# A change to a kernel

A Trainium2 kernel in raw Bass. Each change is traced through the code before it is run; then its result is given, and at the end why.

## The inputs

From the reference program:

~~~python
kernel_name = 'mk_adaln_d1_jaxref_r8_2b9be3'
~~~

The reference program's inputs, by name, type and shape:

~~~text
L0_attn_x: float32 [8, 512, 128]
L0_attn_Wq: float32 [128, 128]
L0_attn_bq: float32 [128]
L0_attn_Wk: float32 [128, 128]
L0_attn_bk: float32 [128]
L0_attn_Wv: float32 [128, 128]
L0_attn_bv: float32 [128]
L0_attn_Wp: float32 [128, 128]
L0_attn_bp: float32 [128]
L0_ffn_shared_gate: float32 [256, 128]
L0_ffn_shared_up: float32 [256, 128]
L0_ffn_shared_down: float32 [128, 256]
L0_ffn_gate_w: float32 [8, 128, 256]
L0_ffn_up_w: float32 [8, 128, 256]
L0_ffn_down_w: float32 [8, 256, 128]
L0_ffn_router_w: float32 [8, 128]
L0_ffn_routing_bias: float32 [8]
L0_c: float32 [8, 128]
L0_wmod: float32 [128, 768]
~~~

## The kernel

This version passes the check below. Parts that the changes do not touch are left out, as marked.

~~~python
from contextlib import ExitStack
import concourse.bass as bass
from concourse import mybir
ALU = mybir.AluOpType
ACT = mybir.ActivationFunctionType
AX_X = mybir.AxisListType.X
F32 = mybir.dt.float32
BF16 = mybir.dt.bfloat16
P = 128
B, T, C = 8, 512, 128
H = 16
DH = C // H
TT = T // P
HG = 4
G = H // HG
SLOTS = G * TT
E, I = 8, 256
IC = I // P
PARTS = 3
PROD = PARTS * PARTS * DH
# ... lines 21 to 29 left out
K_TOP = 2
# ... lines 31 to 36 left out
def adaln_block(nc: bass.Bass, x, Wq, bq, Wk, bk, Wv, bv, Wp, bp, sh_gate, sh_up, sh_down,
                gate_w, up_w, down_w, router_w, routing_bias, c, wmod, out):
    ctx = ExitStack()
    with ctx:
        def sb(name, shape, dt=F32):
            return ctx.enter_context(nc.sbuf_tensor(name, shape, dt))
        def psum(name, shape):
            return ctx.enter_context(nc.psum_tensor(name, shape, F32))
        def sem(name):
            return ctx.enter_context(nc.semaphore(name))
# ... lines 47 to 49 left out
        misc = psum("misc", [P, T])
        misc_bf = misc[:, :].bitcast(BF16)
        qs = [sb(f"qs{i}", [P, H, T], BF16) for i in range(2)]
        ks = [sb(f"ks{i}", [P, H, T], BF16) for i in range(2)]
# ... lines 54 to 57 left out
        scratch = [b[:].rearrange("p h t -> p (h t)") for b in pt]
# ... lines 59 to 61 left out
        ident = sb("ident", [P, P])
# ... lines 63 to 65 left out
        wT = sb("wT", [P, 4, C])
        bias_qkv = sb("bias_qkv", [P, 3])
        silu_T = sb("silu_T", [P, B])
# ... lines 69 to 80 stand in the diff
        hT = sb("hT", [P, T])
        qk_f = [sb(f"qk_f{i}", [P, T]) for i in range(2)]
        qk_r = sb("qk_r", [P, T])
        qk_parts = [sb(f"qk_parts{i}", [P, PARTS, T], BF16) for i in range(2)]
        neg_max = [sb(f"neg_max{i}", [P, HG, TT]) for i in range(2)]
        m_rows = [sb(f"m_rows{i}", [HG * TT, M_PARTS, P], BF16) for i in range(2)]
        y_strips = sb("y_strips", [P, T])
        y_rden = sb("y_rden", [P, TT, HG])
        y_tok = sb("y_tok", [P, TT, C])
        yT = sb("yT", [P, T])
        wp_ga = sb("wp_ga", [P, C])
# ... lines 92 to 97 stand in the diff
        router_bias = sb("router_bias", [P, E])
        shared_w = sb("shared_w", [P, 4, P])
        shared_down = sb("shared_down", [P, IC, C])
# ... lines 101 to 127 left out
        ln2 = sb("ln2", [P, TT, C])
# ... lines 129 to 133 left out
        earlier = sb("earlier", [P, E, E])
# ... lines 135 to 161 left out
        results = [[(odd_q, odd_k)[b // (B // 2)][:, (2 * (b % (B // 2)) + k) * T:(2 * (b % (B // 2)) + k + 1) * T]
                    .rearrange("p (t c) -> p t c", t=TT) for k in range(K_TOP)] for b in range(B)]
# ... lines 164 to 169 stand in the diff
        c_loaded = sem("c_loaded")
        consts_ready = sem("consts_ready")
# ... lines 172 to 176 left out
        rstd1_ready = sem("rstd1_ready")
        ln1_ready = sem("ln1_ready")
        first_ready = sem("first_ready")
        rest_ready = sem("rest_ready")
        parts_ready = sem("parts_ready")
        q_stored = sem("q_stored")
        k_stored = sem("k_stored")
        key_ones = [sem(f"key_ones{i}") for i in range(2)]
# ... lines 185 to 200 left out
        bp_ga_ready = sem("bp_ga_ready")
        stack_loaded = [[sem(f"stack_loaded{i}_{g}") for g in range(G)] for i in range(2)]
        misc_full = sem("misc_full")
        misc_free = sem("misc_free")
# ... lines 205 to 213 left out
        wp_ga_ready = sem("wp_ga_ready")
# ... lines 215 to 217 left out
        h2_ready = sem("h2_ready")
# ... lines 219 to 242 left out
        out_chain = sem("out_chain")
        pad_ready = sem("pad_ready")
# ... lines 245 to 264 stand in the diff
            def __init__(self, const, it=0):
                self.const, self.it = const, it
                self.n = 2 * it + const
                self.par = const % 2
                self.half = it + const // 2
            def plus(self, k):
                return Batch(self.const + k, self.it)
        def use(b, what):
            if b.const == -1:
                return BEFORE.index(what)
            if b.const == 0:
                return len(BEFORE) + FIRST.index(what)
            steady = len(BEFORE) + len(FIRST) + (b.n - 1) * len(STEADY)
            return steady + (LAST if b.const == B - 1 else STEADY).index(what)
# ... lines 279 to 282 left out
        AHEAD, B0, B1, B_LAST = Batch(-1), Batch(0), Batch(1), Batch(B - 1)
# ... lines 284 to 296 left out
        def first_part(dve, b, i, done):
            if b.const > 0:
                dve.wait_ge((q_stored, k_stored)[i], 48 * b.n)
            dve.wait_ge(misc_free, done + 1)
            dve.tensor_copy(qk_parts[i][:, 0, :], qk_f[i][:]).then_inc(first_ready, 1)
        def split_qk(eng, b, i):
            parts, f = qk_parts[i], qk_f[i]
            eng.wait_ge(first_ready, 2 * b.n + i + 1)
            if b.const > 0 or i > 0:
                eng.wait_ge(parts_ready, 2 * b.n + i)
            eng.tensor_tensor(qk_r[:], f[:], parts[:, 0, :], ALU.subtract).then_inc(rest_ready, 1)
            hold(eng, rest_ready, 4 * b.n + 2 * i + 1)
            eng.tensor_copy(parts[:, 1, :], qk_r[:]).then_inc(rest_ready, 1)
# ... lines 310 to 318 stand in the diff
        def hold(eng, sem_, value):
            eng.wait_ge(sem_, value)
            eng.sem_inc(held[eng.engine], 1)
        block = ctx.enter_context(nc.Block())
        @block.sync
        def _(sp):
# ... lines 325 to 330 left out
            sp.dma_start(bp_bc[:], bp.partition_broadcast(P)).then_inc(small_loaded, 16)
            sp.dma_start(router_nat[:], router_w).then_inc(c_loaded, 16)
            sp.dma_start(router_bias[:], routing_bias.partition_broadcast(P)).then_inc(small_loaded, 16)
# ... lines 334 to 336 left out
            def load_x(b):
                sp.wait_ge(ln1_ready, TT * b.n)
                sp.dma_start(x_in[:], x[bass.ds(b.n % B, 1)].rearrange("o (t p) c -> p (o t) c", p=P)).then_inc(x_in_loaded, 16)
            def store_parts(b, i):
                if b.const >= 2:
                    for g in range(G):
                        hold(sp, stack_loaded[b.par][g], STACK_DMAS * b.half)
                sp.wait_ge(parts_ready, 2 * b.n + i + 1)
# ... lines 345 to 365 stand in the diff
                    sp.dma_start(qs[b.par][MROW + k:MROW + k + 1, HG * g:HG * (g + 1), :].rearrange("p h (t q) -> p (h t) q", t=TT),
                                 m_rows[g % 2][:, k, :]).then_inc(m_row_loaded[g % 2], 16)
            def load_x_again(b):
                if b.const > 0:
# ... lines 370 to 378 stand in the diff
            for i in range(2):
                store_parts(B1, i)
            def body(b, first, last):
                spread_max(b, 1, use(b, "m1"))
                if not last:
                    load_stack(b.plus(1), 0)
                load_x_again(b)
                spread_max(b, 2, use(b, "m2"))
                if not last:
# ... lines 388 to 393 stand in the diff
                    spread_max(b.plus(1), 0, use(b, "m0"))
                    load_stack(b.plus(1), 3)
                    store_parts(b.plus(2), 1)
# ... lines 397 to 405 left out
            for e in range(E):
                row = sp.value_load(end_row[0:1, e:e + 1], min_val=e * REGION, max_val=e * REGION + TOKENS)
                sp.dma_start(routed_dram[bass.ds(row, P), :], pad_row[:]).then_inc(padding_written, 16)
# ... lines 409 to 411 left out
            def load_unit(u, slot, wait):
# ... lines 413 to 416 left out
                sp.dma_start(xu[slot], routed_dram[bass.ds(row, P), :]).then_inc(xu_loaded[slot], 16)
# ... lines 418 to 422 left out
            for slot in range(RING):
                sp.wait_ge(yu_sent[slot], 16 * UNITS // RING)
# ... lines 425 to 434 left out
            sp.wait_ge(k_stored, 48 * (B + 1))
        @block.gpsimd
        def _(pool):
            pool.memset(ident[:], 0.0).then_inc(setup_pool, 1)
            pool.wait_ge(setup_pool, 1)
            pool.affine_select(out=ident[:], in_=ident[:], compare_op=ALU.not_equal, fill=1.0, base=0,
# ... lines 441 to 447 stand in the diff
            pool.affine_select(out=earlier_token[:], in_=ones_bf[:], compare_op=ALU.is_gt, fill=0.0, base=0,
                               pattern=[[1, P]], channel_multiplier=-1).then_inc(consts_ready, 1)
            pool.memset(marks[:], 0.0).then_inc(consts_ready, 1)
            pool.sem_inc(rows_free, 2)
# ... lines 452 to 463 left out
                      allow_small_or_imprecise_dtypes=True).then_inc(consts_ready, 1)
            pool.affine_select(out=earlier[:], in_=ones_bf[:, 0:E * E].rearrange("p (e f) -> p e f", e=E), compare_op=ALU.is_gt,
# ... lines 466 to 478 stand in the diff
                pool.wait_ge(x_ep_loaded, 16 * (b.n + 1))
                pool.tensor_tensor(x_ep[:], x_ep[:], bp_ga[:].unsqueeze(1).to_broadcast([P, TT, C]),
# ... lines 481 to 493 stand in the diff
            def scatter(b):
                hold(pool, rows_ready, b.n + 1)
                for k in range(K_TOP):
                    for t in range(TT):
                        pool.indirect_dma_start(out=routed_dram, out_offset=bass.IndirectOffsetOnAxis(ap=row_u[:, k, t:t + 1], axis=0),
                                                in_=rec[b.par][:, k, t, :], in_offset=None).then_inc(scattered, 16)
                pool.wait_ge(scattered, BATCH_ROWS * (b.n + 1))
# ... lines 501 to 509 stand in the diff
                if not last:
                    rstd(mv1, ve1, var1_ready, rstd1, rstd1_ready, stats1_ready, b.plus(2))
                if not first:
                    rstd(mv2, ve2, var2_ready, rstd2, rstd2_ready, stats2_ready, b.plus(-1))
                if not first:
                    modulate2(b.plus(-1))
                residual(b)
                if not last:
                    split_qk(pool, b.plus(2), 0)
# ... lines 519 to 525 stand in the diff
            scatter(B_LAST)
            def send_unit(u, slot):
                hold(pool, yu_ready, u + 1)
                pool.indirect_dma_start(out=result_dram, out_offset=bass.IndirectOffsetOnAxis(ap=home_u[:, slot:slot + 1], axis=0),
                                        in_=y_u[slot], in_offset=None, bounds_check=K_TOP * TOKENS - 1,
                                        oob_is_err=False).then_inc(yu_sent[slot], 16)
# ... lines 532 to 534 left out
            for b in range(B):
                r = results[b]
                pool.wait_ge(results_loaded[b], 16 * K_TOP)
                pool.tensor_tensor(r[0], r[0], r[1], ALU.add).then_inc(results_added, 1)
        @block.scalar
        def _(act):
            act.dma_start(wmod_sb[:], wmod).then_inc(c_loaded, 16)
            act.wait_ge(misc_full, use(AHEAD, "wT") + 1)
            act.activation(wT[:].rearrange("p i c -> p (i c)"), misc[:], ACT.Copy).then_inc(misc_free, 1)
            act.wait_ge(misc_full, use(AHEAD, "c") + 1)
            act.activation(router_T[:], misc[:, B:B + E], ACT.Copy)
            act.activation(silu_T[:], misc[:, 0:B], ACT.Silu).then_inc(misc_free, 1)
            act.wait_ge(misc_full, use(AHEAD, "mod") + 1)
            act.activation(mod_T[:, 0, :], misc[:, 0:B], ACT.Identity)
            act.activation(mod_T[:, 1, :], misc[:, B:2 * B], ACT.Identity, bias=1.0).then_inc(misc_free, 1)
            act.wait_ge(misc_free, use(AHEAD, "mod") + 1)
            act.wait_ge(small_loaded, 80)
            def project_in(b, done):
                act.wait_ge(misc_full, done + 1)
                nb = b.n % B
                act.activation(hT[:], misc[:], ACT.Identity, bias=mod_T[:, 0, bass.ds(nb, 1)],
                               scale=mod_T[:, 1, bass.ds(nb, 1)]).then_inc(misc_free, 1)
            def evacuate_qk(b, i, done):
                act.wait_ge(misc_full, done + 1)
                if b.const > 0:
                    act.wait_ge(parts_ready, 2 * (b.n - 1) + i + 1)
                act.activation(qk_f[i][:], misc[:], ACT.Identity, bias=bias_qkv[:, i:i + 1]).then_inc(misc_free, 1)
            def evacuate_v(b, done):
                act.wait_ge(misc_full, done + 1)
                act.activation(vs[b.par][:, :, :, 0:DH], misc[:].rearrange("p (t h d) -> p t h d", t=TT, d=DH),
                               ACT.Copy).then_inc(misc_free, 1)
            def exponentials(b, n):
# ... lines 567 to 569 left out
                for hh in range(HG):
                    act.wait_ge(st_full, HG * quad + hh + 1)
                    act.activation(pt[n % 2][:, hh, :], score_bank(b, n, hh), ACT.Exp, scale=SCALE).then_inc(exp_done, 1)
            def evacuate_y(b, g):
                act.wait_ge(pv_done, SLOTS * b.n + TT * (g + 1))
                act.activation(y_strips[:], pv_bank[:], ACT.Copy).then_inc(y_evacuated, 1)
            def evacuate_yT(done):
                act.wait_ge(misc_full, done + 1)
                act.activation(yT[:], misc[:], ACT.Identity, bias=bias_qkv[:, 2:3]).then_inc(misc_free, 1)
            def evacuate_h2T(b, done):
                act.wait_ge(misc_full, done + 1)
                act.activation(h2T_now[:], misc[:], ACT.Copy)
                act.activation(h2T[:, bass.ds(T * b.n, T)], misc[:], ACT.Copy).then_inc(misc_free, 1)
            def exp_minus_logits(b, done):
                act.wait_ge(misc_free, done + 1)
                act.activation(probs[:], logits[:], ACT.Exp, scale=-1.0).then_inc(sig_exp, 1)
            project_in(B0, use(AHEAD, "ln1_0"))
            for i, w in enumerate("qk"):
# ... lines 588 to 607 stand in the diff
                    if n == 0 and not first:
                        evacuate_y(b.plus(-1), G - 1)
                    if n == 0 and first:
# ... lines 611 to 616 stand in the diff
                        evacuate_yT(use(b, "yT"))
                    if n == 7 and not last:
                        project_in(b.plus(2), use(b, "ln1"))
                    if n == 10 and not first:
                        evacuate_h2T(b.plus(-1), use(b, "h2T"))
                    if n == 12 and not first:
                        exp_minus_logits(b.plus(-1), use(b, "lg"))
                    if n in (4, 8, 12):
                        if n > 4 or not first:
                            act.wait_ge(misc_full, use(b, ("y3", "y0", "y1")[n // 4 - 1]) + 1)
# ... lines 627 to 630 left out
            def shared_silu(b, j):
                act.wait_ge(s_full, IC * b + j + 1)
                if b >= 1:
                    act.wait_ge(s_act, IC * (b - 1) + j + 1)
                act.activation(silu_s[:, j, :], mx_bank[j][:, 0, :], ACT.Silu).then_inc(s_silu, 1)
            act.wait_ge(misc_full, use(B_LAST, "y2") + 1)
            evacuate_y(B_LAST, G - 1)
            shared_silu(0, 0)
            shared_silu(0, 1)
            evacuate_yT(use(B_LAST, "yT_last"))
            shared_silu(1, 0)
# ... lines 642 to 651 stand in the diff
            def unit_xT(u, slot):
                act.wait_ge(xuT_full, u + 1)
                act.activation(xuT[slot % 2], mx_bank[0][:, slot % 2, 0:P], ACT.Copy).then_inc(xuT_ready, 1)
            def unit_silu(u, slot, wait):
# ... lines 656 to 658 left out
                act.activation(silu_u[slot % 2], st_bank[slot % 2][:, 0:I], ACT.Silu).then_inc(silu_ready, 1)
            def unit_y(u, slot, turn, wait):
                act.wait_ge(yu_full, u + 1)
                if wait:
                    act.wait_ge(yu_sent[slot], 16 * turn)
                act.activation(y_u[slot], (pv_bank, misc)[slot % 2][:, 0:C], ACT.Copy, scale=w_u[slot]).then_inc(yu_ready, 1)
# ... lines 665 to 679 left out
                    unit_step(RING * it + k, k, it)
            for i in range(UNITS - RING, UNITS + 2):
# ... lines 682 to 687 stand in the diff
            dve.tensor_scalar(w_neg, w_nat[:], 0.0, None, ALU.is_lt).then_inc(setup_dve, 1)
            dve.wait_ge(setup_dve, 2)
# ... lines 690 to 716 left out
            def maxima(b, g, hh, halves=(0, 1)):
                for half in halves:
                    fill = 2 * HG * (G * b.n + g) + 2 * hh + half
                    dve.wait_ge(mx_full, fill + 1)
                    dve.tensor_reduce(neg_max[g % 2][:, hh, 2 * half:2 * half + 2], mx_bank[half][:], AX_X, ALU.max,
                                      negate=True).then_inc(mx_free, 1)
            def split_max(b, g, done):
                rows, nm = m_rows[g % 2], misc[0:HG * TT, 0:P]
                dve.wait_ge(misc_full, done + 1)
                if b.const > 0 or g >= 2:
                    dve.wait_ge(m_row_loaded[g % 2], ROW_DMAS * (2 * b.n + g // 2))
                dve.tensor_copy(rows[:, 0, :], nm).then_inc(m_chain, 1)
                dve.wait_ge(m_chain, G * b.n + g + 1)
                dve.tensor_tensor(rows[:, 1, :], nm, rows[:, 0, :], ALU.subtract).then_inc(misc_free, 1)
            def normalise_y(b, g, done):
                y = misc[:].rearrange("p (t s d) -> p t s d", t=TT, d=32)
                dve.wait_ge(misc_full, done + 1)
                dve.reciprocal(y_rden[:], y[:, :, :, DH]).then_inc(rden_ready, 1)
                dve.wait_ge(rden_ready, G * b.n + g + 1)
                dve.tensor_tensor(y_tok[:, :, g * 32:(g + 1) * 32].rearrange("p t (s d) -> p t s d", d=DH),
                                  y[:, :, :, 0:DH], y_rden[:].unsqueeze(3).to_broadcast([P, TT, HG, DH]),
                                  ALU.mult).then_inc(misc_free, 1)
            def residual_sum(b, done):
                dve.wait_ge(xres_ready, b.n + 1)
                dve.wait_ge(misc_full, done + 1)
                dve.tensor_tensor(x1[:, bass.ds(TT * b.n, TT), :], misc[:].rearrange("p (t c) -> p t c", t=TT), x_ep[:],
                                  ALU.add).then_inc(misc_free, 1)
                hold(dve, misc_free, done + 1)
            def add_router_bias(b, done):
                dve.wait_ge(misc_full, done + 1)
                dve.tensor_tensor(logits[:], misc[:, 0:TT * E].rearrange("p (t e) -> p t e", t=TT),
                                  router_bias[:].unsqueeze(1).to_broadcast([P, TT, E]), ALU.add).then_inc(misc_free, 1)
# ... lines 749 to 760 left out
            def choose(b):
                step = 2 + 2 * TT
                link(dve.tensor_copy(top_ef[:], top_e[:, :, 0:K_TOP]), b, step + 1, wait=False)
# ... lines 764 to 766 left out
                for k in range(K_TOP):
                    dve.tensor_tensor(rec[b.par][:, k, :, C], top_p[:, :, k], p_rsum[:], ALU.mult).then_inc(weights_ready, 1)
# ... lines 769 to 771 left out
                dve.tensor_tensor(marks[:, 0:TT, :], chosen[:, 0], chosen[:, 1], ALU.add).then_inc(marks_ready, 1)
            def assign_rows(b, done):
                now, nxt = next_row[b.par], next_row[1 - b.par]
                dve.wait_ge(misc_full, done + 1)
                dve.tensor_tensor(place[:], misc[:, 0:TT * E].rearrange("p (t e) -> p t e", t=TT),
                                  now[:].unsqueeze(1).to_broadcast([P, TT, E]), ALU.add).then_inc(rank_chain, 1)
                dve.tensor_tensor(nxt[:], now[:], misc[:, TT * E:(TT + 1) * E], ALU.add).then_inc(misc_free, 1)
                dve.wait_ge(rank_chain, 3 * b.n + 1)
                dve.tensor_tensor(picked[:], chosen[:], place[:].unsqueeze(1).to_broadcast([P, K_TOP, TT, E]),
                                  ALU.mult).then_inc(rank_chain, 1)
                dve.wait_ge(rank_chain, 3 * b.n + 2)
                dve.tensor_reduce(row_f[:], picked[:], AX_X, ALU.add).then_inc(rank_chain, 1)
# ... lines 784 to 791 stand in the diff
                dve.scalar_tensor_tensor(gate_rows, gate_rows, -1.0, gate_rows, ALU.mult, ALU.max).then_inc(gate_chain, 1)
                dve.wait_ge(gate_chain, 3)
                dve.tensor_scalar(gate_rows, gate_rows, 0.25, None, ALU.max).then_inc(gate_chain, 1)
                dve.wait_ge(gate_chain, 4)
# ... lines 796 to 808 stand in the diff
            split_max(B0, 0, use(AHEAD, "m0"))
            maxima(B0, 1, 0, (1,))
            for i, w in enumerate("qk"):
                first_part(dve, B1, i, use(AHEAD, w + "_1"))
            for hh in range(1, HG):
                maxima(B0, 1, hh)
            def body(b, first, last):
                for n in range(SLOTS):
# ... lines 817 to 822 left out
                    if n == 2 and not first:
                        normalise_y(b.plus(-1), G - 1, use(b, "y3"))
# ... lines 825 to 830 stand in the diff
                        layer_norm2(b.plus(-1))
                    if n in (6, 11, 13):
# ... lines 833 to 849 left out
            def shared_act(b, j):
                dve.wait_ge(s_silu, IC * b + j + 1)
                if b >= 2:
                    dve.wait_ge(s_down, b - 1)
# ... lines 854 to 860 stand in the diff
                                  gb_bc[:, b:b + 1, :].to_broadcast([P, TT, C]), ALU.mult).then_inc(s_gated, 1)
                dve.wait_ge(s_gated, b + 1)
                dve.tensor_tensor(x1[:, TT * b:TT * (b + 1), :], x1[:, TT * b:TT * (b + 1), :], gated, ALU.add).then_inc(s_out, 1)
# ... lines 864 to 868 left out
            def region_tables():
                used = next_row[B % 2]
                dve.wait_ge(misc_free, use(B_LAST, "rank_last") + 1)
# ... lines 872 to 900 left out
            shared_act(1, 1)
            shared_sum(0)
            layer_norm2(B_LAST)
            shared_act(2, 0)
# ... lines 905 to 918 stand in the diff
            shared_act(5, 1)
            shared_sum(4)
            shared_act(6, 0)
            unit_tables()
            shared_act(6, 1)
# ... lines 924 to 931 stand in the diff
                    dve.wait_ge(yu_sent[slot], 16 * turn)
                dve.tensor_copy(w_u[slot], xu[slot][:, C:C + 1])
                dve.tensor_copy(home_u[:, slot:slot + 1], xu[slot][:, C + 1:C + 2]).then_inc(xu_read, 1)
            def unit_act(u, slot, wait):
# ... lines 936 to 938 left out
                dve.tensor_tensor(act_u[slot % WRING], silu_u[slot % 2], st_bank[slot % 2][:, I:2 * I], ALU.mult).then_inc(act_ready, 1)
            def experts_of(turn):
                return dve.value_load(turn_experts[0:1, bass.ds(turn, 1)], min_val=0, max_val=E ** RING - 1)
            def unit_weights(u, slot, experts, wait):
                shift = E.bit_length() - 1
                first = dve.snap(dve.to_reg(((experts >> (shift * slot)) & (E - 1)) * (2 * I)), min_val=0, max_val=(E - 1) * 2 * I)
                if wait:
                    dve.wait_ge(gu_full, u - WRING + 1)
                dve.tensor_copy(w_unit[slot % WRING], gate_up[:].rearrange("p e i -> p (e i)")[:, bass.ds(first, 2 * I)]).then_inc(w_ready, 1)
# ... lines 948 to 955 left out
            dve.wait_ge(routed_loaded, 64)
            dve.wait_ge(tables_ready, 3)
# ... lines 958 to 963 stand in the diff
                unit_step(i, i, 0, experts, wait_act=i >= WRING, reuse_rows=i + 2 >= RING, reuse_w=i + 2 >= WRING)
            with dve.Fori(1, UNITS // RING - 1) as it:
# ... lines 966 to 971 left out
            for b in range(B):
# ... lines 973 to 975 left out
                dve.tensor_tensor(r, r, gb_bc[:, b:b + 1, :].to_broadcast([P, TT, C]), ALU.mult).then_inc(out_chain, 1)
                dve.wait_ge(out_chain, b + 1)
                dve.tensor_tensor(xb, xb, r, ALU.add).then_inc(out_ready, 1)
        @block.tensor
        def _(pe):
# ... lines 981 to 984 left out
            def free(done):
                pe.wait_ge(misc_free, done)
            pe.wait_ge(consts_ready, 2)
            pe.wait_ge(setup_dve, 7)
            transposes(lambda i: w_nat[:, i, :]).then_inc(misc_full, 1)
# ... lines 990 to 992 left out
            pe.transpose(misc[:, B:B + E], router_nat[:], ident[0:E, 0:E]).then_inc(misc_full, 1)
# ... lines 994 to 997 left out
            last.then_inc(misc_full, 1)
            def ln1_T(b, done):
                free(done)
                pe.wait_ge(ln1_ready, TT * (b.n + 1))
                transposes(lambda t: ln1[:, t, :]).then_inc(misc_full, 1)
            def project(i, done):
                free(done)
                pe.matmul(misc[:], wT[:, i, :], hT[:], start=True, stop=True).then_inc(misc_full, 1)
# ... lines 1006 to 1032 left out
            def router_logits(done):
                free(done)
                for t in range(TT):
                    last = pe.matmul(misc[:, t * E:(t + 1) * E], h2T_now[:, t * P:(t + 1) * P], router_T[:],
                                     start=True, stop=True)
                last.then_inc(misc_full, 1)
            def ranks(b, done):
                free(done)
                pe.wait_ge(marks_ready, b.n + 1)
                pe.matmul(misc[:, 0:(TT + 1) * E], earlier_token[:], marks[:].rearrange("p t e -> p (t e)"), start=True, stop=True)
                for t in range(TT):
                    last = pe.matmul(misc[:, (t + 1) * E:(TT + 1) * E], ones_bf[:],
                                     marks[:, t:t + 1, :].to_broadcast([P, TT - t, E]), start=False, stop=True,
                                     skip_group_check=True)
                last.then_inc(misc_full, 1)
            def max_scores(b, g, hh, half):
                h = HG * g + hh
                fill = 2 * HG * (G * b.n + g) + 2 * hh + half
                if b.const > 0 or g > 0 or hh > 0:
                    pe.wait_ge(mx_free, fill - 1)
# ... lines 1053 to 1057 left out
            def scores(b, n, hh):
                h, j = HG * (n // TT) + hh, n % TT
                fill = HG * (SLOTS * b.n + n) + hh
                if wide(b, n) and hh == 2 and n == SLOTS // 2:
                    pe.wait_ge(mx_free, 2 * HG * G * B)
                elif wide(b, n):
                    pe.wait_ge(exp_done, fill - HG + 1 + (n == SLOTS // 2 and hh < 2) * 2)
                elif b.const > 0 or n > 0 or hh >= 2:
                    pe.wait_ge(exp_done, fill - 1)
                pe.matmul(score_bank(b, n, hh), ks[b.par][0:STACK, h, j * P:(j + 1) * P], qs[b.par][0:STACK, h, :],
                          start=True, stop=True).then_inc(st_full, 1)
            def products(b, n):
                g, j = n // TT, n % TT
                quad = SLOTS * b.n + n
                pe.wait_ge(exp_done, HG * (quad + 1))
                if j == 0 and (b.const > 0 or g > 0):
                    pe.wait_ge(y_evacuated, G * b.n + g)
                for hh in range(HG):
                    last = pe.matmul(pv_bank[32 * hh:32 * (hh + 1), :], vs[b.par][:, j, HG * g + hh, :], pt[n % 2][:, hh, :],
                                     start=(j == 0), stop=(j == TT - 1))
                last.then_inc(pv_done, 1)
            ln1_T(B0, use(AHEAD, "ln1_0"))
# ... lines 1080 to 1087 stand in the diff
                free(done)
                pe.wait_ge(shared_loaded, 48)
# ... lines 1090 to 1102 stand in the diff
                    pe.wait_ge(stack_loaded[0][g], STACK_DMAS)
                max_scores(B0, g, hh, half)
                if fill == 1:
                    project(1, use(AHEAD, "k_1"))
                if fill == 2:
# ... lines 1108 to 1119 stand in the diff
                if n == 2 and not first:
# ... lines 1121 to 1126 stand in the diff
                    y_T(b, 0, use(b, "y0"))
                if n == 7 and not last:
# ... lines 1129 to 1141 left out
            def body(b, first, last):
                for n in range(SLOTS):
# ... lines 1144 to 1148 left out
                    if j == 0 and ahead:
                        pe.wait_ge(stack_loaded[ahead_b.par][ahead_g], STACK_DMAS * (ahead_b.half + 1))
# ... lines 1151 to 1170 left out
            def shared_up(b, j):
                if b >= 1:
                    pe.wait_ge(s_act, IC * (b - 1) + j + 1)
                for which in range(2):
                    last = pe.matmul(mx_bank[j][:, which, :], shared_w[:, IC * which + j, :], h2T[:, T * b:T * (b + 1)],
                                     start=True, stop=True)
                last.then_inc(s_full, 1)
# ... lines 1178 to 1187 left out
            pe.wait_ge(exp_done, HG * SLOTS * B)
# ... lines 1189 to 1192 left out
            shared_up(1, 0)
            project_out(B_LAST, use(B_LAST, "out_last"))
            shared_up(1, 1)
            shared_dn(0)
# ... lines 1197 to 1211 stand in the diff
                shared_dn(b - 1)
            def experts_of(turn):
                return pe.value_load(turn_experts[0:1, bass.ds(turn, 1)], min_val=0, max_val=E ** RING - 1)
# ... lines 1215 to 1217 left out
            def unit_T(u, slot, turn):
                pe.wait_ge(xu_loaded[slot], 16 * (turn + 1))
                pe.transpose(mx_bank[0][:, slot % 2, 0:P], xu[slot][:, 0:C], ident[:]).then_inc(xuT_full, 1)
            def unit_up(u, slot, wait):
# ... lines 1222 to 1229 left out
            def unit_dn(u, slot, start, wait):
# ... lines 1231 to 1279 left out
        args.append(nc.dram_tensor(name, a.shape, mybir.dt.from_np(a.dtype), kind="ExternalInput").ap())
# ... lines 1281 to 1283 left out
~~~

## The check

Each version is built for the chip and then run in the instruction-level simulator with its race detector on. The run must end, and the outputs must be finite and agree with the reference within bounds. A version can fail by a data race, a semaphore race, a deadlock, NaN or inf, wrong values, a read of memory that it has not written, or a refusal by the build. The simulator fills memory that was never written with NaN and refuses most reads of bytes that still belong to an earlier tile. The race detector takes semaphore waits and drains, with what follows from them, as order. Queue order serves between TensorE's matmuls and transposes, except in the row-tile case below; on another engine it does not order a compute instruction's write after an earlier compute instruction's read, whatever the distance. It also counts as data races, when nothing orders them, two engines on one PSUM bank and 32-partition quadrant, reads included; two matmuls from different row tiles of one tiling mode into one bank and quadrant; and two Pool instructions in which different Q7 cores both read or both write the same 16 partitions, the cores being counted from each operand's start partition. A wait on an engine's compute instruction covers its earlier compute instructions. Most reads of SBUF or PSUM bytes last written under another tensor's name are refused, padding included.

## Change 1, to the kernel above

~~~diff
--- before.py
+++ after.py
@@ -69,12 +69,8 @@
         wmod_sb = sb("wmod_sb", [P, 6 * C])
         mod_T = sb("mod_T", [P, 2, B])
         bp_bc = sb("bp_bc", [P, C])
-        mod_bc = sb("mod_bc", [P, B, 4, C])
-        ga_bc, sb_bc, cb_bc, gb_bc = (mod_bc[:, :, k, :] for k in range(4))
-        batch_row = scratch[1][0:B, 0:B * P].rearrange("p (b q) -> p b q", q=P)
-        mod_rows = scratch[1][0:B, B * P:B * P + 4 * C].rearrange("p (k c) -> p k c", c=C)
-        gate_sign = scratch[1][0:B, B * P + 4 * C:B * P + 6 * C].rearrange("p (k c) -> p k c", c=C)
-        gate_rows = mod_rows[:, 0:4:3, :]
+        gb_bc = sb("gb_bc", [P, B, C])
+        mod_now = [sb(f"mod_now{i}", [P, 3, C]) for i in range(2)]
         x_in = sb("x_in", [P, TT, C])
         x_ep = sb("x_ep", [P, TT, C])
         ln1 = sb("ln1", [P, TT, C])
@@ -92,6 +88,9 @@
         bp_ga = sb("bp_ga", [P, C])
         c_nat = sb("c_nat", [B, C])
         h2T = sb("h2T", [P, B * T])
+        mod_rows = h2T[0:B, 0:4 * C].rearrange("p (k c) -> p k c", c=C)
+        gate_sign = h2T[0:B, 4 * C:6 * C].rearrange("p (k c) -> p k c", c=C)
+        gate_rows = mod_rows[:, 0:4:3, :]
         h2T_now = sb("h2T_now", [P, T])
         router_nat = sb("router_nat", [E, C])
         router_T = sb("router_T", [P, E])
@@ -164,6 +163,8 @@
         q_dram = [nc.dram_tensor(f"q_parts{i}", (DH, PARTS, H, T), BF16).ap() for i in range(2)]
         routed_dram = nc.dram_tensor("routed", (E * REGION + P, REC), F32).ap()
         result_dram = nc.dram_tensor("results", (K_TOP * TOKENS, C), F32).ap()
+        mod_dram = nc.dram_tensor("mod_rows", (B, 3, C), F32).ap()
+        gb_dram = nc.dram_tensor("gb_rows", (B, C), F32).ap()
         k_dram = [nc.dram_tensor(f"k_parts{i}", (PARTS, DH, H, T), BF16).ap() for i in range(2)]
         w_loaded = sem("w_loaded")
         small_loaded = sem("small_loaded")
@@ -245,20 +246,20 @@
         stats1_chain = sem("stats1_chain")
         stats2_chain = sem("stats2_chain")
         v_cleared = [sem(f"v_cleared{i}") for i in range(2)]
-        bc_ready = sem("bc_ready")
-        batch_row_ready = sem("batch_row_ready")
+        mod_stored = sem("mod_stored")
+        mod_loaded = [sem(f"mod_loaded{i}") for i in range(2)]
+        gb_loaded = sem("gb_loaded")
         gate_chain = sem("gate_chain")
         gates_ready = sem("gates_ready")
         held = {e: sem(f"held_{n}") for n, e in (("sp", nc.sync.engine), ("pool", nc.gpsimd.engine), ("dve", nc.vector.engine),
                                                  ("pe", nc.tensor.engine))}
-        BEFORE = ["wT", "c", "mod", "ln1_0", "q_0", "k_0", "v_0", "rows", "ln1_1", "q_1", "k_1", "shared1", "shared2",
-                  "bc0", "bc1", "bc2", "bc3", "m0", "bc4", "bc5", "bc6", "bc7"]
+        BEFORE = ["wT", "c", "mod", "ln1_0", "q_0", "k_0", "v_0", "ln1_1", "q_1", "k_1", "shared1", "shared2", "m0"]
         AT_SLOT = [["v"], ["m1"], ["y3"], ["yT"], ["out"], ["m2"], ["y0"], ["ln1"], ["q"], ["m3"], ["h2T"], ["y1"],
                    ["lg", "m0"], ["y2"], ["k"], ["rank"]]
         STEADY = [u for slot in AT_SLOT for u in slot]
         OF_BEFORE = ("y3", "yT", "out", "h2T", "lg", "rank")
         OF_AFTER = ("v", "ln1", "q", "k", "m0")
-        FIRST = [u for u in STEADY if u not in OF_BEFORE]
+        FIRST = [u for n, slot in enumerate(AT_SLOT) for u in slot + ["rows"] * (n == 3) if u not in OF_BEFORE]
         LAST = [u for u in STEADY if u not in OF_AFTER]
         LAST += [u + "_last" for u in OF_BEFORE]
         class Batch:
@@ -310,9 +311,9 @@
             eng.wait_ge(rest_ready, 4 * b.n + 2 * i + 2)
             eng.tensor_tensor(parts[:, 2, :], qk_r[:], parts[:, 1, :], ALU.subtract).then_inc(parts_ready, 1)
         two_ones = 1.0 + 0x3F80 * 2.0 ** -23
-        def fill_fixed(eng, i):
+        def fill_keys(eng, i):
             eng.memset(ks[i][ONES0:ONES0 + 32].rearrange("p h t -> p (h t)").bitcast(F32), two_ones).then_inc(key_ones[i], 1)
-            eng.wait_ge(key_ones[i], 1)
+        def fill_values(eng, i):
             eng.memset(vs[i][:], 0.0).then_inc(v_cleared[i], 1)
             eng.wait_ge(v_cleared[i], 1)
             eng.memset(vs[i][:, :, :, DH], 1.0).then_inc(v_ready[i], 1)
@@ -345,21 +346,37 @@
                 dram, stored = ((q_dram[b.par].rearrange("d i h t -> i d h t"), q_stored), (k_dram[b.par], k_stored))[i]
                 for j in range(PARTS):
                     sp.dma_start(dram[j].rearrange("d h t -> h d t"), qk_parts[i][:, j, :]).then_inc(stored, 16)
-            def load_stack(b, g):
+            def load_q_stack(b, g):
                 if b.const >= 2:
                     hold(sp, pv_done, SLOTS * (b.n - 1))
                 elif g == 0:
                     sp.wait_ge(key_ones[b.par], 1)
                 sp.wait_ge(q_stored, 48 * (b.n + 1))
-                heads = slice(HG * g, HG * (g + 1))
                 for j in range(PARTS):
                     r = j * PARTS * DH
-                    sp.dma_start(qs[b.par][r:r + PARTS * DH, heads, :], q_dram[b.par].rearrange("d i h t -> (d i) h t")[:, heads, :]
+                    sp.dma_start(qs[b.par][r:r + PARTS * DH, HG * g:HG * (g + 1), :],
+                                 q_dram[b.par].rearrange("d i h t -> (d i) h t")[:, HG * g:HG * (g + 1), :]
                                  ).then_inc(stack_loaded[b.par][g], 16)
+            def load_stack(b, g):
+                load_q_stack(b, g)
                 sp.wait_ge(k_stored, 48 * (b.n + 1))
                 for i in range(PARTS):
-                    sp.dma_start(ks[b.par][i:PROD:PARTS, heads, :], k_dram[b.par].rearrange("j d h t -> (j d) h t")[:, heads, :]
+                    sp.dma_start(ks[b.par][i:PROD:PARTS, HG * g:HG * (g + 1), :],
+                                 k_dram[b.par].rearrange("j d h t -> (j d) h t")[:, HG * g:HG * (g + 1), :]
                                  ).then_inc(stack_loaded[b.par][g], 16)
+            def store_modulation():
+                sp.wait_ge(gates_ready, 1)
+                sp.dma_start(mod_dram, mod_rows[:, 0:3, :]).then_inc(mod_stored, 16)
+                sp.dma_start(gb_dram, mod_rows[:, 3, :]).then_inc(mod_stored, 16)
+            def load_modulation(b):
+                if b.const == 0:
+                    sp.wait_ge(mod_stored, 32)
+                if b.const >= 2:
+                    sp.wait_ge(wp_ga_ready, b.n - 1)
+                    sp.wait_ge(bp_ga_ready, b.n - 1)
+                    sp.wait_ge(h2_ready, K_TOP * (b.n - 1))
+                sp.dma_start(mod_now[b.par][:].rearrange("p k c -> p (k c)"),
+                             mod_dram[b.n].rearrange("k c -> (k c)").partition_broadcast(P)).then_inc(mod_loaded[b.par], 16)
             def spread_max(b, g, done):
                 sp.wait_ge(misc_free, done + 1)
                 for k in range(M_PARTS):
@@ -370,9 +387,9 @@
                     sp.wait_ge(stats2_ready, TT * b.n)
                 sp.dma_start(x_ep[:], x[bass.ds(b.n, 1)].rearrange("o (t p) c -> p (o t) c", p=P)).then_inc(x_ep_loaded, 16)
             load_x(B1)
-            for i in range(2):
-                store_parts(B0, i)
-            for g in range(G):
+            store_parts(B0, 0)
+            load_q_stack(B0, 0)
+            for g in range(1, G):
                 load_stack(B0, g)
             load_x(B1.plus(1))
             spread_max(B0, 0, use(AHEAD, "m0"))
@@ -388,6 +405,14 @@
                     load_stack(b.plus(1), 1)
                     load_x(b.plus(3))
                 spread_max(b, 3, use(b, "m3"))
+                if first:
+                    store_modulation()
+                    load_modulation(b)
+                if not last:
+                    load_modulation(b.plus(1))
+                if b.const == 3:
+                    sp.dma_start(gb_bc[:].rearrange("p b c -> p (b c)"), gb_dram.rearrange("b c -> (b c)").partition_broadcast(P)
+                                 ).then_inc(gb_loaded, 16)
                 if not last:
                     load_stack(b.plus(1), 2)
                     store_parts(b.plus(2), 0)
@@ -441,7 +466,6 @@
                                pattern=[[-1, P]], channel_multiplier=1).then_inc(consts_ready, 1)
             pool.wait_ge(consts_ready, 1)
             pool.tensor_copy(ident_bf[:], ident[:]).then_inc(consts_ready, 1)
-            pool.tensor_copy(batch_row, ident[0:B, 0:B].unsqueeze(2).to_broadcast([B, B, P])).then_inc(batch_row_ready, 1)
             pool.memset(minus_half[:], -0.5).then_inc(setup_pool, 1)
             pool.memset(ones_bf[:], 1.0).then_inc(setup_pool, 1)
             pool.wait_ge(setup_pool, 3)
@@ -466,13 +490,15 @@
                                fill=0.0, base=0, pattern=[[1, E], [-1, E]], channel_multiplier=0).then_inc(consts_ready, 1)
             pool.iota(home[:], pattern=[[TOKENS, K_TOP], [P, TT]], base=0, channel_multiplier=1,
                       allow_small_or_imprecise_dtypes=True).then_inc(setup_pool, 1)
+            fill_values(pool, 0)
             def rstd(mv, ve, ve_ready, out_, ready, stats_ready, b):
                 hold(pool, stats_ready, TT * (b.n + 1))
                 pool.tensor_scalar(ve[:], mv[:, :, 1], EPS, None, ALU.add).then_inc(ve_ready, 1)
                 pool.wait_ge(ve_ready, b.n + 1)
                 pool.tensor_tensor(out_[:], ve[:], minus_half[:], ALU.pow).then_inc(ready, 1)
             def residual(b):
-                ga = ga_bc[:, bass.ds(b.n, 1), :].rearrange("p o c -> p (o c)")
+                ga = mod_now[b.par][:, 0, :]
+                pool.wait_ge(mod_loaded[b.par], 16 * (b.half + 1))
                 pool.tensor_tensor(bp_ga[:], bp_bc[:], ga, ALU.mult).then_inc(bp_ga_ready, 1)
                 pool.tensor_tensor(wp_ga[:], wT[:, 3, :], ga, ALU.mult).then_inc(wp_ga_ready, 1)
                 pool.wait_ge(bp_ga_ready, b.n + 1)
@@ -481,13 +507,13 @@
                                    ALU.add).then_inc(xres_ready, 1)
             def modulate2(b):
                 pool.wait_ge(ln2_ready, TT * (b.n + 1))
-                pool.tensor_tensor(ln2[:], ln2[:], cb_bc[:, bass.ds(b.n, 1), :].to_broadcast([P, TT, C]),
+                pool.tensor_tensor(ln2[:], ln2[:], mod_now[b.par][:, 2:3, :].to_broadcast([P, TT, C]),
                                    ALU.mult).then_inc(h2_chain, 1)
                 pool.wait_ge(h2_chain, b.n + 1)
                 pool.wait_ge(rows_free, b.n + 1)
                 for k in range(K_TOP):
                     pool.tensor_tensor(rec[b.par][:, k, :, 0:C], ln2[:],
-                                       sb_bc[:, bass.ds(b.n, 1), :].to_broadcast([P, TT, C]), ALU.add).then_inc(h2_ready, 1)
+                                       mod_now[b.par][:, 1:2, :].to_broadcast([P, TT, C]), ALU.add).then_inc(h2_ready, 1)
                 pool.tensor_copy(rec[b.par][:, :, :, C + 1], home[:]).then_inc(home_ready, 1)
                 hold(pool, home_ready, 2 * b.n + 1)
                 pool.tensor_scalar(home[:], home[:], float(T), None, ALU.add).then_inc(home_ready, 1)
@@ -501,9 +527,11 @@
                 pool.sem_inc(rows_free, 1)
             pool.wait_ge(setup_pool, 4)
             rstd(mv1, ve1, var1_ready, rstd1, rstd1_ready, stats1_ready, B0)
+            pool.wait_ge(ln1_ready, TT)
+            fill_keys(pool, 1)
+            pool.wait_ge(key_ones[1], 1)
+            fill_values(pool, 1)
             rstd(mv1, ve1, var1_ready, rstd1, rstd1_ready, stats1_ready, B1)
-            pool.wait_ge(rstd1_ready, 2)
-            fill_fixed(pool, 1)
             split_qk(pool, B1, 0)
             split_qk(pool, B1, 1)
             def body(b, first, last):
@@ -519,7 +547,6 @@
                     split_qk(pool, b.plus(2), 1)
                 if not first:
                     scatter(b.plus(-1))
-            pool.wait_ge(bc_ready, B)
             batches(body)
             rstd(mv2, ve2, var2_ready, rstd2, rstd2_ready, stats2_ready, B_LAST)
             modulate2(B_LAST)
@@ -588,20 +615,21 @@
                 evacuate_qk(B0, i, use(AHEAD, w + "_0"))
             act.wait_ge(v_ready[0], 1)
             evacuate_v(B0, use(AHEAD, "v_0"))
-            act.wait_ge(misc_full, use(AHEAD, "rows") + 1)
-            act.activation(mod_rows.rearrange("p k c -> p (k c)"), misc[0:B, :], ACT.Copy).then_inc(misc_free, 1)
+            act.wait_ge(parts_ready, 2)
+            for j in range(PARTS):
+                act.dma_start(k_dram[0][j].rearrange("d h t -> h d t"), qk_parts[1][:, j, :]).then_inc(k_stored, 16)
             project_in(B1, use(AHEAD, "ln1_1"))
+            act.wait_ge(key_ones[0], 1)
+            act.wait_ge(k_stored, 48)
+            for i in range(PARTS):
+                act.dma_start(ks[0][i:PROD:PARTS, 0:HG, :], k_dram[0].rearrange("j d h t -> (j d) h t")[:, 0:HG, :]
+                              ).then_inc(stack_loaded[0][0], 16)
             for i, w in enumerate("qk"):
                 evacuate_qk(B1, i, use(AHEAD, w + "_1"))
             act.wait_ge(misc_full, use(AHEAD, "shared1") + 1)
             act.activation(shared_w[:].rearrange("p j i -> p (j i)"), misc[:], ACT.Copy).then_inc(misc_free, 1)
             act.wait_ge(misc_full, use(AHEAD, "shared2") + 1)
             act.activation(shared_down[:].rearrange("p j c -> p (j c)"), misc[:, 0:IC * C], ACT.Copy).then_inc(misc_free, 1)
-            for b in range(B):
-                act.wait_ge(misc_full, use(AHEAD, f"bc{b}") + 1)
-                act.activation(mod_bc[:, b].rearrange("p k c -> p (k c)"), misc[:], ACT.Copy).then_inc(misc_free, 1)
-                act.wait_ge(misc_free, use(AHEAD, f"bc{b}") + 1)
-                act.sem_inc(bc_ready, 1)
             def body(b, first, last):
                 for n in range(SLOTS):
                     exponentials(b, n)
@@ -611,6 +639,9 @@
                         act.wait_ge(v_ready[1], 1)
                     if n == 0 and not last:
                         evacuate_v(b.plus(1), use(b, "v"))
+                    if n == 3 and first:
+                        act.wait_ge(misc_full, use(b, "rows") + 1)
+                        act.activation(mod_rows.rearrange("p k c -> p (k c)"), misc[0:B, :], ACT.Copy).then_inc(misc_free, 1)
                     if n == 8 and not last:
                         evacuate_qk(b.plus(2), 0, use(b, "q"))
                     if n == 3 and not first:
@@ -642,10 +673,10 @@
             shared_silu(1, 1)
             shared_silu(2, 0)
             shared_silu(2, 1)
+            shared_silu(3, 0)
             evacuate_h2T(B_LAST, use(B_LAST, "h2T_last"))
-            shared_silu(3, 0)
+            shared_silu(3, 1)
             exp_minus_logits(B_LAST, use(B_LAST, "lg_last"))
-            shared_silu(3, 1)
             for b in range(4, B):
                 for j in range(IC):
                     shared_silu(b, j)
@@ -682,6 +713,7 @@
                 unit_step(i, i % RING, i // RING, has_silu=i < UNITS, has_xT=i + 2 < UNITS)
         @block.vector
         def _(dve):
+            fill_keys(dve, 0)
             dve.wait_ge(w_loaded, 64)
             dve.tensor_reduce(alpha[:], w_nat[:], AX_X, ALU.add, apply_absolute_value=True).then_inc(setup_dve, 1)
             dve.tensor_scalar(w_sgn, w_nat[:], 0.0, None, ALU.is_gt)
@@ -784,8 +816,8 @@
                 dve.wait_ge(rank_chain, 3 * b.n + 3)
                 dve.wait_ge(rows_free, b.n + 2)
                 dve.tensor_copy(row_u[:], row_f[:]).then_inc(rows_ready, 1)
-            def gate_modulation():
-                dve.wait_ge(misc_free, use(AHEAD, "rows") + 1)
+            def gate_modulation(done):
+                dve.wait_ge(misc_free, done + 1)
                 dve.tensor_scalar(mod_rows[:, 2, :], mod_rows[:, 2, :], 1.0, None, ALU.add).then_inc(gate_chain, 1)
                 dve.tensor_scalar(gate_sign, gate_rows, 0.0, 2.0, ALU.is_ge, ALU.mult).then_inc(gate_chain, 1)
                 dve.wait_ge(gate_chain, 2)
@@ -796,13 +828,12 @@
                 dve.scalar_tensor_tensor(gate_rows, gate_sign, -1.0, gate_rows, ALU.add, ALU.mult).then_inc(gates_ready, 1)
             stats1(B0)
             layer_norm1(B0)
-            fill_fixed(dve, 0)
-            for i, w in enumerate("qk"):
-                first_part(dve, B0, i, use(AHEAD, w + "_0"))
-                split_qk(dve, B0, i)
             stats1(B1)
+            first_part(dve, B0, 0, use(AHEAD, "q_0"))
+            split_qk(dve, B0, 0)
             layer_norm1(B1)
-            gate_modulation()
+            first_part(dve, B0, 1, use(AHEAD, "k_0"))
+            split_qk(dve, B0, 1)
             for hh in range(HG):
                 maxima(B0, 0, hh)
             maxima(B0, 1, 0, (0,))
@@ -825,6 +856,8 @@
                     if n == 4 and not first:
                         residual_sum(b.plus(-1), use(b, "out"))
                         stats2(b.plus(-1))
+                    if n == 4 and first:
+                        gate_modulation(use(b, "rows"))
                     if n == 5 and not last:
                         layer_norm1(b.plus(2))
                     if n == 7 and not first:
@@ -854,7 +887,7 @@
                 dve.tensor_tensor(act_s[:, b % 2, j, :], silu_s[:, j, :], mx_bank[j][:, 1, :], ALU.mult).then_inc(s_act, 1)
             def shared_sum(b):
                 dve.wait_ge(s_down, b + 1)
-                dve.wait_ge(bc_ready, B)
+                dve.wait_ge(gb_loaded, 16)
                 if b >= 1:
                     dve.wait_ge(s_out, b)
                 dve.tensor_tensor(gated, st_bank[b % 2][:].rearrange("p (t c) -> p t c", t=TT),
@@ -905,14 +938,14 @@
             shared_act(2, 1)
             shared_sum(1)
             shared_act(3, 0)
+            shared_act(3, 1)
             add_router_bias(B_LAST, use(B_LAST, "lg_last"))
-            shared_act(3, 1)
             likeliest(B_LAST)
             choose(B_LAST)
             shared_act(4, 0)
+            shared_act(4, 1)
             assign_rows(B_LAST, use(B_LAST, "rank_last"))
             shared_sum(2)
-            shared_act(4, 1)
             region_tables()
             shared_sum(3)
             shared_act(5, 0)
@@ -924,8 +957,6 @@
             shared_sum(5)
             shared_act(7, 0)
             shared_act(7, 1)
-            shared_sum(6)
-            shared_sum(7)
             def unit_rows(u, slot, turn, wait):
                 dve.wait_ge(xu_loaded[slot], 16 * (turn + 1))
                 if wait:
@@ -958,6 +989,8 @@
             experts = [experts_of(0)]
             for u in range(2):
                 unit_weights(u, u, experts[0], False)
+            shared_sum(6)
+            shared_sum(7)
             for u in range(2):
                 unit_rows(u, u, 0, False)
             for i in range(RING):
@@ -1080,8 +1113,6 @@
             project(0, use(AHEAD, "q_0"))
             project(1, use(AHEAD, "k_0"))
             project_v(use(AHEAD, "v_0"))
-            free(use(AHEAD, "rows"))
-            pe.matmul(misc[0:B, :], silu_T[:], wmod_sb[:, 2 * C:6 * C], start=True, stop=True).then_inc(misc_full, 1)
             ln1_T(B1, use(AHEAD, "ln1_1"))
             project(0, use(AHEAD, "q_1"))
             def shared_T(done, first, count):
@@ -1090,13 +1121,9 @@
                 for j in range(count):
                     last = pe.transpose(misc[:, j * P:(j + 1) * P], nat[:, first + j, :], ident[:])
                 last.then_inc(misc_full, 1)
-            def spread_modulation(b):
-                free(use(AHEAD, f"bc{b}"))
-                if b == 0:
-                    pe.wait_ge(batch_row_ready, 1)
-                    pe.wait_ge(gates_ready, 1)
-                pe.matmul(misc[:], batch_row[:, b, :], mod_rows.rearrange("p k c -> p (k c)"),
-                          start=True, stop=True).then_inc(misc_full, 1)
+            def modulation_rows(done):
+                free(done)
+                pe.matmul(misc[0:B, :], silu_T[:], wmod_sb[:, 2 * C:6 * C], start=True, stop=True).then_inc(misc_full, 1)
             for fill in range(2 * 2 * HG):
                 g, hh, half = fill // (2 * HG), fill // 2 % HG, fill % 2
                 if fill % (2 * HG) == 0:
@@ -1108,12 +1135,8 @@
                     shared_T(use(AHEAD, "shared1"), 0, 4)
                 if fill == 3:
                     shared_T(use(AHEAD, "shared2"), 4, IC)
-                if 4 <= fill < 8:
-                    spread_modulation(fill - 4)
                 if fill == 9:
                     max_T(B0, 0, use(AHEAD, "m0"))
-                if 10 <= fill < 14:
-                    spread_modulation(fill - 6)
             def between(b, n, first, last):
                 if n in (1, 5, 9):
                     max_T(b, n // 4 + 1, use(b, f"m{n // 4 + 1}"))
@@ -1121,6 +1144,8 @@
                     y_T(b.plus(-1), G - 1, use(b, "y3"))
                 if n == 3 and not first:
                     all_y_T(use(b, "yT"))
+                if n == 3 and first:
+                    modulation_rows(use(b, "rows"))
                 if n == 4 and not first:
                     project_out(b.plus(-1), use(b, "out"))
                 if n == 6:
@@ -1197,15 +1222,15 @@
             shared_up(2, 0)
             shared_up(2, 1)
             shared_dn(1)
+            shared_up(3, 0)
             h2_T(B_LAST, use(B_LAST, "h2T_last"))
-            shared_up(3, 0)
-            router_logits(use(B_LAST, "lg_last"))
             shared_up(3, 1)
             shared_dn(2)
+            router_logits(use(B_LAST, "lg_last"))
             shared_up(4, 0)
-            ranks(B_LAST, use(B_LAST, "rank_last"))
             shared_up(4, 1)
             shared_dn(3)
+            ranks(B_LAST, use(B_LAST, "rank_last"))
             for b in range(5, B):
                 for j in range(IC):
                     shared_up(b, j)
~~~

### Trace

1. The diff, hunk by hunk.
 - SBUF: `mod_bc` becomes `gb_bc` and `mod_now[2]`. `mod_rows` and `gate_sign` move from `scratch[1]` to `h2T[0:8, 0:768]`.
 - `mod_dram`, `gb_dram` and the semaphores `mod_stored`, `mod_loaded[2]`, `gb_loaded` are new.
 - The misc order drops `bc0..7`, and `rows` moves to slot 3 of batch 0.
 - `fill_fixed` is split into key and value fills.
 - SP: q and k stack loads are split. Modulation stores and loads are added.
 - Pool: `batch_row` goes, fills move, and residual and `modulate2` read `mod_now`.
 - ACT: stores the batch 0 k parts and loads the first k stack. `rows` is evacuated at n == 3.
 - DVE: startup is reordered, gates run at n == 4, and the tail moves, with `shared_sum(6)` and `(7)` later.
 - PE: the rows matmul is at n == 3, the spread matmuls go, and the tail is reordered.

2. Space. `mod_bc` took 8*4*128*4 = 16384 bytes per partition. `gb_bc` takes 4096 and the two `mod_now` take 3072. SBUF use shrinks.

3. Misc order. BEFORE now has 13 entries. FIRST starts v, m1, rows, m2, y0. PE issues m1 at n=1, rows at n=3, m2 at n=5, matching. ACT increments `misc_free` once for rows. `gate_modulation` waits `use(b, "rows") + 1`. The numbering agrees.

4. Are the `mod_rows` bytes safe in `h2T`? Batch 0's h2T covers columns 0:512, the same bytes, and batch 1's covers `gate_sign`. The store waits `gates_ready`, the load waits `mod_stored` 32, and Pool's `residual(B0)` waits `mod_loaded[0]` 16. Only after `xres_ready` can `residual_sum(B0)` run, then ln2, h2 and `evacuate_h2T(B0)`. DMA read and gate arithmetic therefore both precede the overwrite. The tensor name is h2T throughout.

5. Reuse of `mod_now`. Body 0 loads batches 0 and 1. Body 1 loads batch 2 into slot 0 after `wp_ga_ready` 1, `bp_ga_ready` 1 and `h2_ready` 2: all batch 0 readers. Body 6 loads batch 7 after values 6, 6 and 12, which cover batch 5. Residual waits 16*(half+1): 16 for batch 1, 32 for batch 2, 64 for batch 7. Each later load starts only after Pool passed the earlier wait, so no count mixes two loads.

6. Does SP block a producer that it feeds? In body 1 SP waits for `modulate2(B0)` after m3. Pool runs that before `residual(B1)`, with ln2 from DVE near n=7 and `rows_free` already 2. In body 0 `residual(B0)` holds Pool until after m3, but rstd for batch 2 is issued first, so `layer_norm1` at n=5 is served. Splits of batch 2 come afterward, and `store_parts(B2)` follows the modulation loads on SP. No cycle appears.

7. Is the gb load issued once? It depends on `b.const == 3`, and `batches` is left out. `batches(body)` receives no engine, while the shown loops use `dve.Fori`; this points to unrolled batches but does not prove it. If unrolled, one load gives 16, after SP's `mod_stored` wait, and `shared_sum` waits 16. `mod_dram[b.n]` is then a constant index, and `mod_dram[b.n]` flattens to 384 elements, fitting `mod_now`.

8. Batch 0 stacks. ACT waits `parts_ready` 2 before storing k, then `key_ones[0]` and `k_stored` 48 before writing `ks[0]`. SP adds three q completions to `stack_loaded[0][0]` and ACT three k completions, so together 96, the former sum. The Trainium skill's DMA page says only a full count shows landing; PE waits for `STACK_DMAS`. SP stores B1's k only after `load_stack(B0, 1)` waited `k_stored` 48, so increments do not mix. `first_part(B1, 1)` waits 48 before overwriting `qk_parts[1]`.

9. Can ACT's new wait lock startup? `parts_ready` 2 needs `layer_norm1(B1)` and B0's second split. The former needs Pool's rstd(B1), preceded by fills and `ln1_ready` 4. The latter needs k_0 evacuated, already earlier on ACT. PE's `ln1_T(B1)` needs only v_0 evacuated. It moves on.

10. DVE now issues `stats1(B1)` right after `layer_norm1(B0)`. Does the mv1 write race the read? x for B1 is loaded after `ln1_ready` 4, so statistics on that x follow the read. `layer_norm1(B1)` overwrites ln1 after `first_part(B0, 0)` waited for q_0, past PE's transposes.

11. Pool key fill starts at partition 64, possibly on different Q7 cores than full-width memsets. The GPSIMD page of the Trainium skill says consecutive Pool instructions are no barrier. Here `ln1_ready` 4 follows `rstd1_ready`, which covers `fill_values(pool, 0)` and rstd(B0). The explicit `key_ones[1]` wait separates the next value fill. Both sides close.

12. Removed `bc_ready` on Pool also covered `bp_bc` and `wT`. The path `mod_loaded`, `gates_ready`, rows evacuation, ACT's `small_loaded` 80 restores that cover.

13. Tail counts. `shared_up(4, 1)` needs `s_act` 8, and DVE runs `shared_act(3, 1)` before the logits. `exp_minus_logits` follows silu(3,1), whose input PE issues before logits. `shared_act(4, *)` needs `s_down` 3, from `shared_dn(2)`; ranks follows `shared_dn(3)`. DVE performs choose before act(4,*), so marks exist. `shared_act(5, 0)` needs `s_down` 4, already issued. The visible chain advances.

14. `shared_sum(6)` and `(7)` now follow the first two `unit_weights`. They read `st_bank[0]` and `[1]`, which unit matmuls overwrite. Could `w_ready` release PE early? `w_ready` no longer covers these sums. A PE wait on `s_out` would close it, but the bodies of `unit_up` and the lines before it are left out. PE's own `shared_dn(7)` is likewise unseen. `unit_act` on DVE comes after both sums, yet orders nothing before the first two matmuls. The printed lines establish neither a race nor its closure.

15. Weighing. The modulation path, stack handover and startup reorder close with printed waits. The riskiest access is the first `unit_up` into `st_bank` against late `shared_sum(6)`, whose guard is not printed; the gb load guard is second. The riskiest new buffer use that is fully visible, `mod_rows` inside `h2T`, is closed by `sp.wait_ge(mod_stored, 32)` and the chain to residual. The forecast is a pass, with a PSUM data race as the leading alternative.

Verdict before the run: it passes the check (chance of passing: 70 in 100).

### Result

The version passed the check. It also gave the right result on a Trainium2 chip.

## Why change 1 passed

A near version failed with a data race:

~~~text
RaceCondition: Serialization hazard (Pool instruction with Q7 core 0 writing SBUF partitions 64-79 then Pool instruction with Q7 core 4 writing SBUF partitions 64-79): the earlier instruction is Pool instruction #33 and engine Pool is only synchronized with Pool instructions through #32 when the current instruction issues; two Q7 cores both reading, or both writing, the same 16 SBUF partitions at the same time can corrupt data and hang the Pool engine (seen on trn2 hardware). Make the Pool engine wait for the earlier instruction's completion before it issues the current one.
Earlier instruction:
[cut]
~~~

From that version to this one:

~~~diff
--- before.py
+++ after.py
@@ -530,4 +530,5 @@
             pool.wait_ge(ln1_ready, TT)
             fill_keys(pool, 1)
+            pool.wait_ge(key_ones[1], 1)
             fill_values(pool, 1)
             rstd(mv1, ve1, var1_ready, rstd1, rstd1_ready, stats1_ready, B1)
~~~

The easiest place to break is the Pool's startup. The old `fill_fixed` held its own `eng.wait_ge(key_ones[i], 1)` between two memsets. The split into `fill_keys` and `fill_values` drops it from the functions, so the caller must supply it. `fill_keys` writes `ks[i][ONES0:ONES0 + 32]`, and `fill_values` writes `vs[i][:]`, all 128 partitions.

Cores count from each operand's start. The message gives core 0 writing partitions 64-79, then core 4 writing the same partitions. The first is the key fill starting at 64, the second the full-width fill; this pairing is likely from the one differing line, as the message prints no buffer name. The buffers differ, but the hazard concerns partitions. Queue order does not hold the cores together: the message says so, and the Trainium skill's GPSIMD engine page agrees. Without the wait, Pool was synchronized only through #32 while #33 was the earlier writer. `pool.wait_ge(key_ones[1], 1)` makes #33 complete first.

On the other side, `pool.wait_ge(ln1_ready, TT)` orders the full-width Pool work before the key fill, since `ln1_ready` 4 follows `rstd1_ready`. For buffer 0 the pair does not arise: DVE runs `fill_keys(dve, 0)` and Pool runs `fill_values(pool, 0)`. The modulation path also holds: `mod_rows` leaves `h2T` under `mod_stored` 32 before batch 0's h2T is written.

The trace in hindsight. One sentence of step 9 is false: `ln1_T(B1)` does not need only v_0 evacuated, since `ln1_T` also has `pe.wait_ge(ln1_ready, TT * (b.n + 1))` and so needs `layer_norm1(B1)`; that comes from DVE and Pool, which do not wait there for ACT's new step, so the step's conclusion stands. Step 11 decided the place the near run exposes: it asked whether a key fill starting at partition 64 meets full-width memsets on other cores, and closed both sides with `ln1_ready` 4 and `key_ones[1]`. The message confirms the start at 64, which no printed line gives. Step 15 nevertheless ranked other accesses as riskiest. Step 14 rested on left-out lines: the guard of the first `unit_up` against `shared_sum(6)` and `shared_sum(7)`. The pass shows the checker found no race there, but which line guards it stays unseen. Step 7 guessed that the batches are unrolled; the pass shows the `gb_loaded` handling is accepted, without showing the body of `batches`.

To carry over. When a Pool helper with an internal wait is split in two, check that each caller restores the wait wherever consecutive Pool instructions start at different partitions and overlap in partitions, even if they write different tensors.
